# A change to a kernel

A Trainium2 kernel in Tile for eight cores. Each change is traced through the code before it is run; then its result is given, and at the end why.

## The inputs

From the reference program:

~~~python
kernel_name = 'mk_audio_tower_d1_tok_audfeat1024_r4_31e672'
~~~

The reference program's inputs, by name, type and shape, before any split over the cores:

~~~text
x: bfloat16 [32, 375, 80]
L0_tok_W1: bfloat16 [640, 256]
L0_tok_b1: bfloat16 [256]
L0_tok_W2: bfloat16 [256, 256]
L0_tok_b2: bfloat16 [256]
L0_tok_gamma: bfloat16 [256]
L0_tok_beta: bfloat16 [256]
L0_attn_kernel: bfloat16 [3, 16, 256, 64]
L0_attn_WO: bfloat16 [1, 1024, 256]
L0_ffn_shared_up: bfloat16 [1, 256, 1024]
L0_ffn_shared_down: bfloat16 [1, 1024, 256]
L0_ffn_routed_up: bfloat16 [8, 256, 1024]
L0_ffn_routed_down: bfloat16 [8, 1024, 256]
L0_ffn_router_w: bfloat16 [256, 8]
~~~

## The kernel

This version passes the check below. Parts that the changes do not touch are left out, as marked.

~~~python
from contextlib import ExitStack
import concourse.bass as bass
import concourse.tile as tile
from concourse import mybir
BF = mybir.dt.bfloat16
F32 = mybir.dt.float32
ACT = mybir.ActivationFunctionType
ALU = mybir.AluOpType
AX = mybir.AxisListType
B, S, H, D = 4, 93, 16, 64
T = B * S
NO = 11
NB = 8 + NO
POOL_COPIES = (0, 1, 2, 5, 8)
SCATTER_AT = {6: (0,), 7: (1,), 8: (2,), 9: (3,), 11: (4,), 13: (5,), 15: (6,), 17: (7,), 19: (8,)}
COPY_AT = {6: (3,), 7: (4,), 9: (6, 5), 11: (8,), 12: (7,), 13: (9,), 15: (10,)}
NS = NB * 64
F16 = mybir.dt.float16
I32 = mybir.dt.int32
TT = 124
EPS = 1e-5
GROUPS = [list(range(8))]
def input_shard_spec():
    return {"x": (("core_a", "core_b", "hbm"), None, None)}
LIMIT = 40.0
def sync_dep(tc, inst, on, kind=mybir.DependencyClass.Sync):
    tc.add_manual_dep(inst.ins, on.ins.name, mybir.DependencyInfo(kind, mybir.DependencyReason.DATA), reason="order")
def kernel(tc, ins, outs):
# ... lines 29 to 33 left out
    ):
        es = ExitStack()
        ep = es.enter_context(tc.sbuf_pool(name="e", bufs=1))
        x = ins["x"]
        xs = ep.tile([94, B, 320], BF, name="xs")
        nc.vector.memset(xs[64:94, :, 240:320], 0.0)
        nc.sync.dma_start(out=xs[0:93, :, :], in_=x[:, 0:372, :].rearrange("b (j f) d -> j b (f d)", f=4))
        CH = [(0, 107), (107, 107), (214, 106)]
        w1 = ep.tile([107, 3, 2, 256], BF, name="w1")
        W1 = ins["L0_tok_W1"].rearrange("(h r) n -> r h n", h=2)
        vec = ep.tile([4, 256], BF, name="vec")
        w2 = ep.tile([128, 2, 256], BF, name="w2")
        for c, (o, n) in enumerate(CH):
            nc.sync.dma_start(out=w1[0:n, c, :, :], in_=W1[o:o + n])
        nc.scalar.dma_start(out=xs[93:94, :, 0:240], in_=x[:, 372:375, :].rearrange("b f d -> b (f d)").unsqueeze(0))
        for i, nm in enumerate(["L0_tok_b1", "L0_tok_b2", "L0_tok_gamma", "L0_tok_beta"]):
            nc.scalar.dma_start(out=vec[i:i + 1, :], in_=ins[nm].rearrange("(a p) -> a p", a=1))
        nc.scalar.dma_start(out=w2[:], in_=ins["L0_tok_W2"].rearrange("(k p) n -> p k n", p=128))
        nc.scalar.preload_act_table_set("natural_log_exp_and_others")
        wqk = ep.tile([128, 2, 2, 1024], BF, name="wqk")
        wqkv = ep.tile([128, 3, 16, 2, 64], BF, name="wqkv")
        wo = wp.tile([128, 8, 256], BF, name="wo")
        rw = wp.tile([128, 2, 8], BF, name="rw")
        up0 = wp.tile([128, 2, 1024], BF, name="up0")
        dn0 = wp.tile([128, 8, 256], BF, name="dn0")
        wr = wp.tile([128, 8, 4096], BF, name="wr")
        for i in range(3):
            nc.sync.dma_start(out=wqkv[:, i].rearrange("p h k d -> p h (k d)"),
                              in_=ins["L0_attn_kernel"][i].rearrange("h (p k) d -> p h (k d)", k=2))
        def late_loads(after):
            wov = ins["L0_attn_WO"][0].rearrange("(d p two) m -> two d p m", two=2, p=8)
            ds = [nc.sync.dma_start(out=wo[t * 64:(t + 1) * 64, :, :], in_=wov[t]) for t in range(2)]
            ds.append(nc.sync.dma_start(out=rw[:], in_=ins["L0_ffn_router_w"].rearrange("(k p) e -> p k e", p=128)))
            for e in range(9):
                us = ins["L0_ffn_shared_up"][0] if e == 0 else ins["L0_ffn_routed_up"][e - 1]
                dd = ins["L0_ffn_shared_down"][0] if e == 0 else ins["L0_ffn_routed_down"][e - 1]
                ds.append(nc.sync.dma_start(out=up0[:] if e == 0 else wr[:, e - 1, 0:2048].rearrange("p (k f) -> p k f", k=2),
                                            in_=us.rearrange("(k p) f -> p k f", p=128)))
                ds.append(nc.sync.dma_start(out=dn0[:] if e == 0 else wr[:, e - 1, 2048:4096].rearrange("p (k m) -> p k m", k=8),
                                            in_=dd.rearrange("(k p) m -> p k m", p=128)))
            for d in ds:
                sync_dep(tc, d, after)
        identf = wp.tile([128, 128], F32, name="identf")
# ... lines 77 to 79 left out
        ident = wp.tile([128, 128], BF, name="ident")
        nc.vector.tensor_copy(ident[:], identf[:])
        ones = wp.tile([128, 128], BF, name="ones")
        nc.vector.memset(ones[:], 1.0)
        onesm = wp.tile([128, 128], BF, name="onesm")
        nc.vector.memset(onesm[:], 1.0 / 256)
        onesf = wp.tile([128, 1], F32, name="onesf")
        nc.vector.memset(onesf[:], 1.0)
        onesff = wp.tile([128, 128], F32, name="onesff")
        nc.vector.memset(onesff[:], 1.0)
        mhalf = wp.tile([128, 2], F32, name="mhalf")
        nc.vector.memset(mhalf[:], -0.5)
        epsc = wp.tile([128, 1], F32, name="epsc")
        nc.vector.memset(epsc[:], EPS)
        seli = wp.tile([32, 4], I32, name="seli")
        nc.gpsimd.iota(seli[:], [[-1, 4]], base=4, channel_multiplier=1)
        sel = wp.tile([32, 4], F32, name="sel")
        nc.vector.tensor_scalar(out=seli[:], in0=seli[:], scalar1=3, scalar2=None, op0=ALU.bitwise_and)
        nc.vector.tensor_scalar(out=sel[:], in0=seli[:], scalar1=0.0, scalar2=0.125, op0=ALU.is_equal, op1=ALU.mult)
        iotaS = wp.tile([128, NS], F16, name="iotaS")
        io8 = wp.tile([128, 8], F32, name="io8")
        io64 = wp.tile([128, 5], F32, name="io64")
        iob = wp.tile([1, NO], F32, name="iob")
        tri = wp.tile([128, 128], BF, name="tri")
        v = ep.tile([93, B, 16, 65], BF, name="v")
        def more_constants():
            nc.gpsimd.memset(v[:, :, :, 64:65], 1.0)
            nc.gpsimd.iota(iotaS[:], [[1, NS]], base=0, channel_multiplier=0, allow_small_or_imprecise_dtypes=True)
            nc.gpsimd.iota(io8[:], [[1, 8]], base=0, channel_multiplier=0, allow_small_or_imprecise_dtypes=True)
            nc.gpsimd.iota(io64[:], [[64, 5]], base=64, channel_multiplier=0, allow_small_or_imprecise_dtypes=True)
            nc.gpsimd.iota(iob[:], [[1, NO]], base=0, channel_multiplier=0, allow_small_or_imprecise_dtypes=True)
            nc.gpsimd.memset(tri[:], 1.0)
            nc.gpsimd.affine_select(out=tri[:], in_=tri[:], compare_op=ALU.is_gt, fill=0.0, base=0,
                                    pattern=[[1, 128]], channel_multiplier=-1)
        more_constants()
        wsq = ep.tile([128, 2], F32, name="wsq")
        junk = ep.tile([128, 2048], BF, name="junk")
        xT = ep.tile([107, 3, B, 94], BF, name="xT")
        hT = ep.tile([128, 2, T], F32, name="hT")
        hhi = sp.tile([128, 2, T], BF, name="hhi")
        hlo = sp.tile([128, 2, T], BF, name="hlo")
        xn = sp.tile([128, 2, T], BF, name="xn")
        with tc.psum_pool(name="p1", bufs=1) as pp:
            pwm = pp.tile([128, 128], F32, name="pwm")
            def warm(n, after=None):
                for _ in range(n):
                    mm = nc.tensor.matmul(pwm[:], ones[:], ones[:], start=True, stop=True)
                    if after is not None:
                        sync_dep(tc, mm, after)
            warm(34)
            for c, (o, n) in enumerate(CH):
                pt = pp.tile([107, B, 94], BF, name="pt", bufs=2)
# ... lines 132 to 134 left out
            pv = pp.tile([128, 4, 4], BF, name="pv", tag="sm")
# ... lines 136 to 138 left out
            vecT = sp.tile([128, 4, 4], F32, name="vecT")
            nc.vector.tensor_copy(vecT[:], pv[:])
            h1f = ep.tile([128, 2, T], F32, name="h1f")
            h1h = ep.tile([128, 2, T], BF, name="h1h")
            h1l = ep.tile([128, 2, T], BF, name="h1l")
            for m in range(2):
                ph = pp.tile([128, T], F32, name="ph", bufs=2)
# ... lines 146 to 155 left out
            h2 = ep.tile([128, 2, T], F32, name="h2")
            st6 = ep.tile([128, 2, 6], F32, name="st6")
            mv = ep.tile([128, 2, 2], F32, name="mv")
            msm = ep.tile([128, 2], F32, name="msm")
            phs = [pp.tile([128, T], F32, name="ph", bufs=2) for m in range(2)]
# ... lines 161 to 172 left out
            ps4 = pp.tile([4, 128], F32, name="ps4", tag="sm")
            nc.tensor.transpose(ps4[:], mv[:].rearrange("p a b -> p (a b)"), identf[:])
            mine = ep.tile([4, 128], F32, name="mine")
            mi = nc.vector.tensor_copy(mine[:], ps4[:])
            every = ep.tile([32, 128], F32, name="every")
# ... lines 178 to 188 left out
            pg = pp.tile([128, 2, 2], F32, name="pg", tag="sm")
            nc.tensor.matmul(pg[:].rearrange("p a b -> p (a b)"), every[:], sel[:], start=True, stop=True)
            g = ep.tile([128, 2, 2], F32, name="g")
            gi = nc.vector.tensor_copy(g[:], pg[:])
            late_loads(gi)
            warm(30, after=gi)
            var = ep.tile([128, 2], F32, name="var")
            ab = ep.tile([128, 2, 2], F32, name="ab")
# ... lines 197 to 203 left out
            hsq = ep.tile([128, 2, T], BF, name="hsq")
            for m in range(2):
                nc.vector.tensor_scalar(out=hhi[:, m, :], in0=h2[:, m, :], scalar1=ab[:, 0, m:m + 1], scalar2=ab[:, 1, m:m + 1],
                                        op0=ALU.mult, op1=ALU.add)
                nc.scalar.activation(hsq[:, m, :], h2[:, m, :], ACT.Square, scale=ab[:, 0, m:m + 1], bias=ab[:, 1, m:m + 1])
            for m in range(2):
                nc.vector.tensor_scalar(out=hT[:, m, :], in0=h2[:, m, :], scalar1=ab[:, 0, m:m + 1], scalar2=ab[:, 1, m:m + 1],
                                        op0=ALU.mult, op1=ALU.add)
                nc.gpsimd.tensor_tensor(hlo[:, m, :], hT[:, m, :], hhi[:, m, :], ALU.subtract)
            pm = pp.tile([128, T], F32, name="pm")
            pq = pp.tile([128, T], F32, name="pq")
# ... lines 215 to 219 left out
            msq = ep.tile([128, T], F32, name="msq")
            rstd = ep.tile([128, T], F32, name="rstd")
            rstdb = ep.tile([128, T], BF, name="rstdb")
            nc.scalar.activation(msq[:], pm[:], ACT.Square)
            nc.vector.tensor_tensor(rstd[:], pq[:], msq[:], ALU.subtract)
            nc.scalar.activation(rstd[:], rstd[:], ACT.Ln, bias=epsc[:])
            nc.scalar.activation(rstdb[:], rstd[:], ACT.Exp, scale=-0.5)
            cen = ep.tile([128, 2, T], BF, name="cen")
            for m in range(2):
                nc.vector.tensor_tensor(cen[:, m, :], hT[:, m, :], pm[:], ALU.subtract)
            for m in range(2):
                nc.vector.tensor_tensor(xn[:, m, :], cen[:, m, :], rstdb[:], ALU.mult)
        flag = sp.tile([1, 1], I32, name="flag")
        acc = sp.tile([128, 3, 256], F32, name="acc")
        ob = sp.tile([128, 3, 256], BF, name="ob")
        xfb = sp.tile([128, 3, 256], BF, name="xfb")
        xTh = sp.tile([128, 2, T], BF, name="xTh")
        lg = sp.tile([124, 3, 8], F32, name="lg")
        m8 = sp.tile([124, 3, 8], F32, name="m8")
        ix = sp.tile([124, 3, 8], mybir.dt.uint32, name="ix")
        def attn_tiles():
            return (ep.tile([128, 2, 8, T], BF, name="qk"), ep.tile([93, B, 1024], BF, name="an"), ep.tile([128, 8, T], BF, name="attnT"),
                    ep.tile([128, 3, 256], F32, name="xf"), ep.tile([128, 2, T], BF, name="xTl"))
        qk, an, attnT, xf, xTl = attn_tiles()
        with tc.psum_pool(name="p2", bufs=1) as pp:
            def attn_pv(b, q, pT):
                for hv in range(2):
                    po = pp.tile([93, 2, 2, 65], F32, name="po", tag="A", bufs=3)
                    for j in range(2):
                        for par in range(2):
                            jj = q * 4 + hv * 2 + j
                            nc.tensor.matmul(po[:, j, par, :], pT[:, par, hv * 2 + j, :], v[:, b, jj * 2 + par, :], start=True, stop=True)
                    rc = ep.tile([93, 4], F32, name="rc", bufs=2)
                    pf = po[:].rearrange("p a b c -> p (a b) c")
                    nc.vector.reciprocal(rc[:], pf[:, :, 64])
                    h0 = q * 8 + hv * 4
                    nc.vector.tensor_tensor(an[:, b, h0 * 64:h0 * 64 + 256].rearrange("p (h d) -> p h d", d=64), pf[:, :, 0:64],
                                            rc[:].unsqueeze(2).broadcast_to([93, 4, 64]), ALU.mult)
            def attn_tr(b):
                pt = pp.tile([128, 8, 94], BF, name="pt", tag="x", bufs=1)
                for p in range(8):
                    nc.tensor.transpose(pt[:, p, 0:93], an[:, b, p * 128:(p + 1) * 128], ident[0:93, 0:93])
                nc.scalar.copy(attnT[:, :, b * S:(b + 1) * S], pt[:, :, 0:93])
            def ln2_a(t):
                ts = slice(t * TT, (t + 1) * TT)
                ph = pp.tile([124, 256], F32, name="ph", tag="A", bufs=3)
                for p in range(8):
                    nc.tensor.matmul(ph[:], attnT[:, p, ts], wo[:, p, :], start=p == 0, stop=False)
                for src in (hhi, hlo):
                    for m in range(2):
                        nc.tensor.matmul(ph[:, m:256:2], src[:, m, ts], ident[:], start=False, stop=src is hlo and m == 1)
                s6 = ep.tile([124, 6], F32, name="s6", bufs=2)
                m2 = ep.tile([124, 2], F32, name="m2", bufs=2)
                r2 = ep.tile([124, 1], F32, name="r2", bufs=2)
                nc.vector.bn_stats(s6[:], ph[:])
                nc.vector.bn_aggr(m2[:], s6[:])
                nc.scalar.copy(acc[0:124, t, :], ph[:])
                nc.vector.tensor_scalar(out=r2[:], in0=m2[:, 1:2], scalar1=EPS, scalar2=None, op0=ALU.add)
                nc.gpsimd.tensor_tensor(r2[:], r2[:], mhalf[0:124, 0:1], ALU.pow)
                nc.vector.tensor_scalar(out=xf[0:124, t, :], in0=ph[:], scalar1=m2[:, 0:1], scalar2=r2[:],
                                        op0=ALU.subtract, op1=ALU.mult)
                nc.gpsimd.tensor_tensor(acc[0:124, t, :], acc[0:124, t, :], xf[0:124, t, :], ALU.add)
            def ln2_b(t):
                ts = slice(t * TT, (t + 1) * TT)
                px = pp.tile([128, 2, TT], F32, name="px", tag="x", bufs=1)
                for k in range(2):
                    nc.tensor.transpose(px[:, k, :], xf[0:124, t, k * 128:(k + 1) * 128], identf[0:124, 0:124])
                nc.scalar.copy(xTh[:, :, ts], px[:])
                nc.vector.tensor_tensor(xTl[:, :, ts], px[:], xTh[:, :, ts], ALU.subtract)
                nc.scalar.copy(xfb[0:124, t, :], xf[0:124, t, :])
                pl = pp.tile([124, 8], F32, name="pl", tag="A", bufs=3)
                i = 0
                for src in (xTh, xTl):
                    for k in range(2):
                        nc.tensor.matmul(pl[:], src[:, k, ts], rw[:, k, :], start=i == 0, stop=i == 3)
                        i += 1
                nc.vector.tensor_copy(lg[:, t, :], pl[:])
                nc.vector.max(m8[:, t, :], lg[:, t, :])
                nc.vector.max_index(ix[:, t, :], m8[:, t, :], lg[:, t, :])
            def project_qk():
                for j in range(8):
                    for i in range(2):
                        pq = pp.tile([128, T], F32, name="pq", tag="A", bufs=3)
                        for k in range(2):
                            nc.tensor.matmul(pq[:], wqk[:, i, k, j * 128:(j + 1) * 128], xn[:, k, :], start=k == 0, stop=k == 1)
                        (nc.vector.tensor_copy if i else nc.scalar.copy)(qk[:, i, j, :], pq[:])
            project_qk()
            def v_half(b, j):
                pq = pp.tile([93, 512], F32, name="pvv", tag="A", bufs=3)
                for k in range(2):
                    nc.tensor.matmul(pq[:], xn[:, k, b * S:(b + 1) * S], wqkv[:, 2, 8 * j:8 * j + 8, k, :], start=k == 0, stop=k == 1)
                (nc.vector.tensor_copy if j else nc.scalar.copy)(v[:, b, 8 * j:8 * j + 8, 0:64], pq[:].rearrange("p (h d) -> p h d", d=64))
            lastexp = [None]
            scl = ep.tile([128, 1], F32, name="scl")
            def scores(b, q):
                bs = slice(b * S, (b + 1) * S)
                ps = pp.tile([93, 2, 512], F32, name="ps", bufs=2)
                for j in range(4):
                    for par in range(2):
                        rs = slice(par * 64, par * 64 + 64)
                        nc.tensor.matmul(ps[:, par, j * 93:j * 93 + 93], qk[rs, 1, q * 4 + j, bs], qk[rs, 0, q * 4 + j, bs],
                                         start=True, stop=True)
                pT = ep.tile([93, 2, 4, 93], BF, name="pT", bufs=3)
                lastexp[0] = nc.scalar.activation(pT[:].rearrange("p a b c -> p a (b c)"), ps[:, :, 0:372], ACT.Exp, scale=scl[0:93, :])
                return pT
            pw = pp.tile([128, 2], F32, name="pw", tag="x", bufs=1)
            nc.tensor.matmul(pw[:], onesff[:], wsq[:], start=True, stop=True)
            nrm = ep.tile([128, 2], F32, name="nrm")
# ... lines 328 to 334 left out
            for i in range(8):
# ... lines 336 to 340 left out
                if i == 7:
                    ln2_a(0)
                if i >= 1:
# ... lines 344 to 346 left out
            attn_pv(3, 1, pTs.pop(7))
            ln2_a(1)
            attn_tr(3)
            ln2_b(0)
            ln2_a(2)
            ln2_b(1)
            ln2_b(2)
        es.close()
        ep = es.enter_context(tc.sbuf_pool(name="f", bufs=1))
        nc.gpsimd.memset(ob[96:128, :, :], 0.0)
        with tc.psum_pool(name="p4", bufs=1) as pp:
            es2 = ExitStack()
            ET = mybir.EngineType
            es2.enter_context(tc.manual_schedule(engines={ET.PE, ET.Activation, ET.DVE, ET.Pool}))
            gs = ep.tile([128, 8, T], BF, name="gs")
            def shared_up(f):
                pu = pp.tile([128, 512], F32, name="pu", tag="u", bufs=2)
                for k in range(2):
                    nc.tensor.matmul(pu[:, 0:T], up0[:, k, f * 128:(f + 1) * 128], xTh[:, k, :], start=k == 0, stop=k == 1)
                nc.scalar.activation(gs[:, f, :], pu[:, 0:T], ACT.Gelu)
            for f in range(4):
                shared_up(f)
            ixf = ep.tile([124, 3, 2], F32, name="ixf")
            nc.vector.tensor_copy(ixf[:], ix[:, :, 0:2])
            oh = ep.tile([124, 3, 2, 8], F32, name="oh")
            nc.vector.tensor_tensor(oh[:], io8[0:124, :].unsqueeze(1).unsqueeze(1).broadcast_to([124, 3, 2, 8]),
                                    ixf[:].unsqueeze(3).broadcast_to([124, 3, 2, 8]), ALU.is_equal)
            mk = ep.tile([124, 3, 8], BF, name="mk")
            nc.vector.tensor_tensor(mk[:], oh[:, :, 0, :], oh[:, :, 1, :], ALU.add)
            pc = pp.tile([128, 8], F32, name="pc", tag="d", bufs=2)
            for t in range(3):
                nc.tensor.matmul(pc[:], ones[0:124, :], mk[:, t, :], start=t == 0, stop=t == 2)
            pq = pp.tile([124, 3, 8], F32, name="pq", tag="d", bufs=2)
# ... lines 380 to 385 left out
            cmp = ep.tile([128, 8, 5], F32, name="cmp")
            nc.vector.tensor_tensor(cmp[:], pc[:].unsqueeze(2).broadcast_to([128, 8, 5]),
                                    io64[:].unsqueeze(1).broadcast_to([128, 8, 5]), ALU.is_gt)
            nb = ep.tile([128, 8], F32, name="nb")
            nc.vector.tensor_reduce(nb[:], cmp[:], AX.X, ALU.add)
            en = ep.tile([128, 8], F32, name="en")
            nc.vector.tensor_tensor_scan(en[:], onesf[:].broadcast_to([128, 8]), nb[:], 0.0, ALU.mult, ALU.add)
            st = ep.tile([128, 8], F32, name="st")
            nc.vector.tensor_tensor(st[:], en[:], nb[:], ALU.subtract)
            nc.vector.tensor_tensor(st[:], st[:], io8[:], ALU.subtract)
            nc.vector.tensor_scalar(out=st[:], in0=st[:], scalar1=64.0, scalar2=448.0, op0=ALU.mult, op1=ALU.add)
            sb = ep.tile([124, 3, 8], F32, name="sb")
            nc.vector.scalar_tensor_tensor(out=sb[:], in0=pq[:], scalar=64.0,
                                           in1=st[0:124, :].unsqueeze(1).broadcast_to([124, 3, 8]), op0=ALU.is_ge, op1=ALU.mult)
            nc.vector.tensor_tensor(sb[:], sb[:], pq[:], ALU.add)
            nc.vector.scalar_tensor_tensor(out=sb[:], in0=io8[0:124, :].unsqueeze(1).broadcast_to([124, 3, 8]), scalar=64.0,
                                           in1=sb[:], op0=ALU.mult, op1=ALU.add)
            nc.vector.tensor_tensor(oh[:], oh[:], sb[:].unsqueeze(2).broadcast_to([124, 3, 2, 8]), ALU.mult)
            sl = ep.tile([124, 3, 2], F32, name="sl")
            nc.vector.tensor_reduce(sl[:], oh[:], AX.X, ALU.add)
            pa = [pp.tile([124, 256], F32, name=f"pa{t}", tag="o", bufs=3) for t in range(3)]
# ... lines 407 to 409 left out
            G = ep.tile([124, 3, NS], BF, name="G")
            xg = ep.tile([128, 2, NS], BF, name="xg")
            HALF = [(0, 512, 512), (512, 704, 352)]
            def one_hot(o, n):
                for t in range(3):
                    ga = ep.tile([124, 704], BF, name="ga", bufs=2)
                    gb = ep.tile([124, 704], BF, name="gb", bufs=2)
                    nc.vector.tensor_scalar(out=ga[:, 0:n], in0=iotaS[0:124, o:o + n], scalar1=sl[:, t, 0:1], scalar2=None, op0=ALU.is_equal)
                    nc.vector.tensor_scalar(out=gb[:, 0:n], in0=iotaS[0:124, o:o + n], scalar1=sl[:, t, 1:2], scalar2=None, op0=ALU.is_equal)
                    nc.vector.tensor_tensor(G[:, t, o:o + n], ga[:, 0:n], gb[:, 0:n], ALU.add)
            def gather(o, n, w):
                for oc in range(o, o + n, w):
                    for m in range(2):
                        pg = pp.tile([128, 512], F32, name="pg", tag="d", bufs=2)
                        for t in range(3):
                            nc.tensor.matmul(pg[:, 0:w], xfb[0:124, t, m * 128:(m + 1) * 128], G[:, t, oc:oc + w], start=t == 0, stop=t == 2)
                        (nc.vector.tensor_copy if m else nc.scalar.copy)(xg[:, m, oc:oc + w], pg[:, 0:w])
            one_hot(*HALF[0][0:2])
            ce = ep.tile([1, NO, 8], F32, name="ce")
            nc.vector.tensor_tensor(ce[:], iob[:].unsqueeze(2).broadcast_to([1, NO, 8]),
                                    en[0:1, :].unsqueeze(1).broadcast_to([1, NO, 8]), ALU.is_ge)
            be = ep.tile([1, NO], F32, name="be")
            nc.vector.tensor_reduce(be[:], ce[:], AX.X, ALU.add)
            bi = ep.tile([1, NO], I32, name="bi")
            nc.vector.tensor_scalar(out=bi[:], in0=be[:], scalar1=7.0, scalar2=None, op0=ALU.min)
            gather(*HALF[0])
            ex = ep.tile([124, 3, 8], F32, name="ex")
            dn_ = ep.tile([124, 3, 8], F32, name="dn_")
            sm = ep.tile([124, 3], F32, name="sm")
            gt = ep.tile([124, 3, 2], F32, name="gt")
            nc.vector.tensor_tensor(ex[:], m8[:], m8[:, :, 0:1].broadcast_to([124, 3, 8]), ALU.subtract)
            nc.scalar.activation(ex[:], ex[:], ACT.Tanh, scale=0.5)
            one_hot(*HALF[1][0:2])
            nc.vector.tensor_scalar(out=dn_[:], in0=ex[:], scalar1=-1.0, scalar2=1.0, op0=ALU.mult, op1=ALU.add)
            nc.vector.reciprocal(dn_[:], dn_[:])
            nc.vector.scalar_tensor_tensor(out=ex[:], in0=ex[:], scalar=1.0, in1=dn_[:], op0=ALU.add, op1=ALU.mult)
            nc.vector.tensor_reduce(sm[:], ex[:], AX.X, ALU.add)
            nc.vector.reciprocal(sm[:], sm[:])
            nc.vector.tensor_tensor(gt[:], ex[:, :, 0:2], sm[:].unsqueeze(2).broadcast_to([124, 3, 2]), ALU.mult)
            dl = ep.tile([124, 3, 2], F32, name="dl")
            ab2 = ep.tile([124, 3, 2], F32, name="ab2")
            nc.vector.tensor_tensor(dl[:, :, 0], sl[:, :, 1], sl[:, :, 0], ALU.subtract)
            nc.vector.tensor_tensor(dl[:, :, 1], gt[:, :, 1], gt[:, :, 0], ALU.subtract)
            nc.vector.reciprocal(dl[:, :, 0], dl[:, :, 0])
            nc.vector.tensor_tensor(ab2[:, :, 0], dl[:, :, 0], dl[:, :, 1], ALU.mult)
            nc.vector.tensor_tensor(ab2[:, :, 1], ab2[:, :, 0], sl[:, :, 0], ALU.mult)
            nc.vector.tensor_tensor(ab2[:, :, 1], gt[:, :, 0], ab2[:, :, 1], ALU.subtract)
            Gg = ep.tile([124, 3, NS], BF, name="Gg")
            def gate_lines(i):
                o, n, _ = HALF[i // 3]
                t = i % 3
                li = ep.tile([124, 704], BF, name="li", bufs=2)
                nc.scalar.activation(li[:, 0:n], iotaS[0:124, o:o + n], ACT.Identity, scale=ab2[:, t, 0:1], bias=ab2[:, t, 1:2])
                nc.vector.tensor_tensor(Gg[:, t, o:o + n], li[:, 0:n], G[:, t, o:o + n], ALU.mult)
            wbs = {}
            def copy_weights(o):
                onp = o in POOL_COPIES
                et, eng = (ET.Pool, nc.gpsimd) if onp else (ET.DVE, nc.vector)
                wc = ep.tile([128, 4096], BF, name="wcp" if onp else "wcv", bufs=3)
                _, (ev,) = nc.values_load_multi_w_load_instructions(
                    bi[0:1, o:o + 1], engines=[et], min_val=0, max_val=7,
                    skip_runtime_bounds_check_because="the value was clamped to 7 and counts from 0")
                eng.tensor_copy(wc[:], wr[:, ev, :])
                wbs[o] = wc
            g1s, yTs = {}, {}
            def weights(b):
                return wr[:, b, :] if b < 8 else wbs[b - 8][:]
            def block_up(b):
                wb = weights(b)
                pu = pp.tile([128, 8, 64], F32, name="pub", tag="u", bufs=2)
                for f in range(8):
                    for k in range(2):
                        nc.tensor.matmul(pu[:, f, :], wb[:, k * 1024 + f * 128:k * 1024 + (f + 1) * 128], xg[:, k, b * 64:b * 64 + 64],
                                         start=k == 0, stop=k == 1)
                g1s[b] = ep.tile([128, 8, 64], BF, name="g1", bufs=3)
                nc.scalar.activation(g1s[b][:], pu[:], ACT.Gelu)
            def block_down(b):
                wb = weights(b)
                pd = pp.tile([128, 2, 64], F32, name="pd", tag="d", bufs=2)
                for m in range(2):
                    for f in range(8):
                        nc.tensor.matmul(pd[:, m, :], wb[:, 2048 + f * 256 + m * 128:2048 + f * 256 + (m + 1) * 128], g1s[b][:, f, :],
                                         start=f == 0, stop=f == 7)
                if b % 2 == 0:
                    yTs[b // 2] = ep.tile([128, 2, 128], BF, name="yT", bufs=3)
                nc.vector.tensor_copy(yTs[b // 2][:, :, b % 2 * 64:b % 2 * 64 + 64], pd[:])
            def scatter(i):
                n = min(128, NS - i * 128)
                pt = pp.tile([128, 5, 128], BF, name="pt", tag="x", bufs=1)
                for t in range(3):
                    nc.tensor.transpose(pt[0:n, t, 0:TT], Gg[:, t, i * 128:i * 128 + n], ident[0:124, 0:124])
                for m in range(2):
                    nc.tensor.transpose(pt[0:n, 3 + m, :], yTs[i][:, m, 0:n], ident[:])
                ST = ep.tile([128, 3, TT], BF, name="ST", bufs=3)
                nc.scalar.copy(ST[0:n], pt[0:n, 0:3, 0:TT])
                y = ep.tile([128, 2, 128], BF, name="y", bufs=3)
                nc.vector.tensor_copy(y[0:n], pt[0:n, 3:5, :])
                return ST, y
            def combine(i, STy):
                ST, y = STy
                n = min(128, NS - i * 128)
                for t in range(3):
                    nc.tensor.matmul(pa[t][:], ST[0:n, t, :], y[0:n].rearrange("p a b -> p (a b)"), start=False, stop=i == 9)
# ... lines 513 to 515 left out
            for b in range(NB + 1):
                if b < NB:
                    block_up(b)
                if b == 2:
                    gather(*HALF[1])
                if b >= 1:
                    block_down(b - 1)
                for i in list(ys):
# ... lines 524 to 526 left out
                if 3 <= b < 9:
                    gate_lines(b - 3)
# ... lines 529 to 537 left out
        with tc.If(fl > 0):
            ep = es.enter_context(tc.sbuf_pool(name="z", bufs=1))
            with tc.psum_pool(name="pz", bufs=1) as pp:
                wqk = ep.tile([128, 2, 2, 1024], BF, name="wqk")
                wqkv = ep.tile([128, 3, 16, 2, 64], BF, name="wqkv")
                v = ep.tile([93, B, 16, 65], BF, name="v")
# ... lines 544 to 552 left out
                for b in range(B):
# ... lines 554 to 556 left out
                    for q in range(2):
                        ps = pp.tile([93, 2, 512], F32, name="ps", bufs=2)
                        mx = ep.tile([93, 2, 4], F32, name="mx")
                        pe = ep.tile([93, 2, 4, 93], BF, name="pe")
# ... lines 561 to 571 left out
                        pt = pp.tile([93, 8, 94], BF, name="fpt", tag="x", bufs=1)
                        pT = ep.tile([93, 2, 4, 93], BF, name="pT", bufs=2)
# ... lines 574 to 580 left out
                for t in range(3):
                    ln2_a(t)
                    ln2_b(t)
                ixf = ep.tile([124, 3, 2], F32, name="ixf")
                nc.vector.tensor_copy(ixf[:], ix[:, :, 0:2])
                oh = ep.tile([124, 3, 2, 8], F32, name="oh")
                nc.vector.tensor_tensor(oh[:], io8[0:124, :].unsqueeze(1).unsqueeze(1).broadcast_to([124, 3, 2, 8]),
                                        ixf[:].unsqueeze(3).broadcast_to([124, 3, 2, 8]), ALU.is_equal)
                gd = ep.tile([124, 3, 8], F32, name="gd")
                ex = ep.tile([124, 3, 8], F32, name="ex")
                sm = ep.tile([124, 3], F32, name="sm")
# ... lines 592 to 598 left out
                for e in range(9):
                    wu = up0[:].rearrange("p k f -> p (k f)") if e == 0 else wr[:, e - 1, 0:2048]
                    wd = dn0[:].rearrange("p f m -> p (f m)") if e == 0 else wr[:, e - 1, 2048:4096]
                    g1 = ep.tile([128, 8, T], BF, name="g1", bufs=2)
                    for f in range(8):
                        pu = pp.tile([128, 2, 512], F32, name="ps", bufs=2)
# ... lines 605 to 608 left out
                    for t in range(3):
                        pd = pp.tile([124, 256], F32, name="pd", tag="A", bufs=3)
# ... lines 611 to 618 left out
        allo = sp.tile([128, 8, 768], BF, name="allo")
# ... lines 620 to 627 left out
~~~

## The check

Each version is built for the chip and then run in the instruction-level simulator with its race detector on. The run must end, and the outputs must be finite and agree with the reference within bounds. A version can fail by a data race, a semaphore race, a deadlock, NaN or inf, wrong values, a read of memory that it has not written, or a refusal by the build. The simulator fills memory that was never written with NaN and refuses most reads of bytes that still belong to an earlier tile. Tile gives a tile its slot at its first write; tiles of one tag take their slots in the order in which the code first writes them, while other ready work may be reordered; a deadlock over slots is found when the kernel is built.

## Change 1, to the kernel above

~~~diff
--- before.py
+++ after.py
@@ -12,7 +12,7 @@
 NO = 11
 NB = 8 + NO
 POOL_COPIES = (0, 1, 2, 5, 8)
-SCATTER_AT = {6: (0,), 7: (1,), 8: (2,), 9: (3,), 11: (4,), 13: (5,), 15: (6,), 17: (7,), 19: (8,)}
+SCATTER_AT = {9: (0,), 10: (1,), 11: (2,), 12: (3,), 13: (4,), 14: (5,), 15: (6,), 17: (7,), 19: (8,)}
 COPY_AT = {6: (3,), 7: (4,), 9: (6, 5), 11: (8,), 12: (7,), 13: (9,), 15: (10,)}
 NS = NB * 64
 F16 = mybir.dt.float16
@@ -43,12 +43,10 @@
         W1 = ins["L0_tok_W1"].rearrange("(h r) n -> r h n", h=2)
         vec = ep.tile([4, 256], BF, name="vec")
         w2 = ep.tile([128, 2, 256], BF, name="w2")
-        for c, (o, n) in enumerate(CH):
-            nc.sync.dma_start(out=w1[0:n, c, :, :], in_=W1[o:o + n])
+        nc.scalar.dma_start(out=w1[0:107, 0:2, :, :], in_=W1[0:214].rearrange("(c r) h n -> r c h n", c=2))
+        nc.sync.dma_start(out=w1[0:106, 2, :, :], in_=W1[214:320])
         nc.scalar.dma_start(out=xs[93:94, :, 0:240], in_=x[:, 372:375, :].rearrange("b f d -> b (f d)").unsqueeze(0))
-        for i, nm in enumerate(["L0_tok_b1", "L0_tok_b2", "L0_tok_gamma", "L0_tok_beta"]):
-            nc.scalar.dma_start(out=vec[i:i + 1, :], in_=ins[nm].rearrange("(a p) -> a p", a=1))
-        nc.scalar.dma_start(out=w2[:], in_=ins["L0_tok_W2"].rearrange("(k p) n -> p k n", p=128))
+        nc.sync.dma_start(out=w2[:], in_=ins["L0_tok_W2"].rearrange("(k p) n -> p k n", p=128))
         nc.scalar.preload_act_table_set("natural_log_exp_and_others")
         wqk = ep.tile([128, 2, 2, 1024], BF, name="wqk")
         wqkv = ep.tile([128, 3, 16, 2, 64], BF, name="wqkv")
@@ -77,6 +75,8 @@
         nc.gpsimd.memset(identf[:], 0.0)
         nc.gpsimd.affine_select(out=identf[:], in_=identf[:], compare_op=ALU.not_equal, fill=1.0, base=0,
                                 pattern=[[-1, 128]], channel_multiplier=1)
+        for i, nm in enumerate(["L0_tok_b1", "L0_tok_b2", "L0_tok_gamma", "L0_tok_beta"]):
+            nc.gpsimd.dma_start(out=vec[i:i + 1, :], in_=ins[nm].rearrange("(a p) -> a p", a=1))
         ident = wp.tile([128, 128], BF, name="ident")
         nc.vector.tensor_copy(ident[:], identf[:])
         ones = wp.tile([128, 128], BF, name="ones")
@@ -107,7 +107,7 @@
             nc.gpsimd.iota(iotaS[:], [[1, NS]], base=0, channel_multiplier=0, allow_small_or_imprecise_dtypes=True)
             nc.gpsimd.iota(io8[:], [[1, 8]], base=0, channel_multiplier=0, allow_small_or_imprecise_dtypes=True)
             nc.gpsimd.iota(io64[:], [[64, 5]], base=64, channel_multiplier=0, allow_small_or_imprecise_dtypes=True)
-            nc.gpsimd.iota(iob[:], [[1, NO]], base=0, channel_multiplier=0, allow_small_or_imprecise_dtypes=True)
+            nc.gpsimd.iota(iob[:], [[1, NO]], base=7, channel_multiplier=0, allow_small_or_imprecise_dtypes=True)
             nc.gpsimd.memset(tri[:], 1.0)
             nc.gpsimd.affine_select(out=tri[:], in_=tri[:], compare_op=ALU.is_gt, fill=0.0, base=0,
                                     pattern=[[1, 128]], channel_multiplier=-1)
@@ -126,7 +126,7 @@
                     mm = nc.tensor.matmul(pwm[:], ones[:], ones[:], start=True, stop=True)
                     if after is not None:
                         sync_dep(tc, mm, after)
-            warm(34)
+            warm(42)
             for c, (o, n) in enumerate(CH):
                 pt = pp.tile([107, B, 94], BF, name="pt", bufs=2)
                 for b in range(B):
@@ -186,12 +186,13 @@
             for i in range(2):
                 sq = nc.scalar.activation(junk[:], wqkv[:, i].rearrange("p h k d -> p (h k d)"), ACT.Square, accum_out=wsq[:, i:i + 1])
                 sync_dep(tc, sq, rl, mybir.DependencyClass.NoSync)
+            warm(14, after=mi)
             pg = pp.tile([128, 2, 2], F32, name="pg", tag="sm")
             nc.tensor.matmul(pg[:].rearrange("p a b -> p (a b)"), every[:], sel[:], start=True, stop=True)
             g = ep.tile([128, 2, 2], F32, name="g")
             gi = nc.vector.tensor_copy(g[:], pg[:])
             late_loads(gi)
-            warm(30, after=gi)
+            warm(38, after=gi)
             var = ep.tile([128, 2], F32, name="var")
             ab = ep.tile([128, 2, 2], F32, name="ab")
             nc.vector.tensor_tensor(var[:], g[:, :, 0], g[:, :, 0], ALU.mult)
@@ -205,10 +206,14 @@
             for m in range(2):
                 nc.vector.tensor_scalar(out=hhi[:, m, :], in0=h2[:, m, :], scalar1=ab[:, 0, m:m + 1], scalar2=ab[:, 1, m:m + 1],
                                         op0=ALU.mult, op1=ALU.add)
-                nc.scalar.activation(hsq[:, m, :], h2[:, m, :], ACT.Square, scale=ab[:, 0, m:m + 1], bias=ab[:, 1, m:m + 1])
+            nc.scalar.activation(hsq[:, 0, :], h2[:, 0, :], ACT.Square, scale=ab[:, 0, 0:1], bias=ab[:, 1, 0:1])
+            nc.vector.tensor_tensor(hsq[:, 1, :], hhi[:, 1, :], hhi[:, 1, :], ALU.mult)
             for m in range(2):
-                nc.vector.tensor_scalar(out=hT[:, m, :], in0=h2[:, m, :], scalar1=ab[:, 0, m:m + 1], scalar2=ab[:, 1, m:m + 1],
-                                        op0=ALU.mult, op1=ALU.add)
+                if m == 0:
+                    nc.scalar.activation(hT[:, m, :], h2[:, m, :], ACT.Identity, scale=ab[:, 0, m:m + 1], bias=ab[:, 1, m:m + 1])
+                else:
+                    nc.vector.tensor_scalar(out=hT[:, m, :], in0=h2[:, m, :], scalar1=ab[:, 0, m:m + 1], scalar2=ab[:, 1, m:m + 1],
+                                            op0=ALU.mult, op1=ALU.add)
                 nc.gpsimd.tensor_tensor(hlo[:, m, :], hT[:, m, :], hhi[:, m, :], ALU.subtract)
             pm = pp.tile([128, T], F32, name="pm")
             pq = pp.tile([128, T], F32, name="pq")
@@ -220,15 +225,17 @@
             msq = ep.tile([128, T], F32, name="msq")
             rstd = ep.tile([128, T], F32, name="rstd")
             rstdb = ep.tile([128, T], BF, name="rstdb")
-            nc.scalar.activation(msq[:], pm[:], ACT.Square)
-            nc.vector.tensor_tensor(rstd[:], pq[:], msq[:], ALU.subtract)
-            nc.scalar.activation(rstd[:], rstd[:], ACT.Ln, bias=epsc[:])
-            nc.scalar.activation(rstdb[:], rstd[:], ACT.Exp, scale=-0.5)
             cen = ep.tile([128, 2, T], BF, name="cen")
+            HV = [slice(0, 186), slice(186, 372)]
+            for hs in HV:
+                nc.scalar.activation(msq[:, hs], pm[:, hs], ACT.Square)
+                nc.vector.tensor_tensor(rstd[:, hs], pq[:, hs], msq[:, hs], ALU.subtract)
+                nc.scalar.activation(rstd[:, hs], rstd[:, hs], ACT.Ln, bias=epsc[:])
+                nc.scalar.activation(rstdb[:, hs], rstd[:, hs], ACT.Exp, scale=-0.5)
             for m in range(2):
                 nc.vector.tensor_tensor(cen[:, m, :], hT[:, m, :], pm[:], ALU.subtract)
-            for m in range(2):
-                nc.vector.tensor_tensor(xn[:, m, :], cen[:, m, :], rstdb[:], ALU.mult)
+            for hs in HV:
+                nc.vector.tensor_tensor(xn[:, :, hs], cen[:, :, hs], rstdb[:, hs].unsqueeze(1).broadcast_to([128, 2, 186]), ALU.mult)
         flag = sp.tile([1, 1], I32, name="flag")
         acc = sp.tile([128, 3, 256], F32, name="acc")
         ob = sp.tile([128, 3, 256], BF, name="ob")
@@ -260,26 +267,29 @@
                 for p in range(8):
                     nc.tensor.transpose(pt[:, p, 0:93], an[:, b, p * 128:(p + 1) * 128], ident[0:93, 0:93])
                 nc.scalar.copy(attnT[:, :, b * S:(b + 1) * S], pt[:, :, 0:93])
-            def ln2_a(t):
+            m2s, r2s, phs2 = {}, {}, {}
+            def ln2_mm(t):
                 ts = slice(t * TT, (t + 1) * TT)
-                ph = pp.tile([124, 256], F32, name="ph", tag="A", bufs=3)
-                for p in range(8):
-                    nc.tensor.matmul(ph[:], attnT[:, p, ts], wo[:, p, :], start=p == 0, stop=False)
+                ph = phs2[t] = pp.tile([124, 256], F32, name="ph", tag="A", bufs=3)
                 for src in (hhi, hlo):
                     for m in range(2):
-                        nc.tensor.matmul(ph[:, m:256:2], src[:, m, ts], ident[:], start=False, stop=src is hlo and m == 1)
+                        nc.tensor.matmul(ph[:, m:256:2], src[:, m, ts], ident[:], start=src is hhi and m == 0, stop=False)
+                for p in range(8):
+                    nc.tensor.matmul(ph[:], attnT[:, p, ts], wo[:, p, :], start=False, stop=p == 7)
+            def ln2_stats(t):
                 s6 = ep.tile([124, 6], F32, name="s6", bufs=2)
-                m2 = ep.tile([124, 2], F32, name="m2", bufs=2)
-                r2 = ep.tile([124, 1], F32, name="r2", bufs=2)
-                nc.vector.bn_stats(s6[:], ph[:])
+                m2 = m2s[t] = ep.tile([124, 2], F32, name="m2", bufs=3)
+                r2 = r2s[t] = ep.tile([124, 1], F32, name="r2", bufs=3)
+                nc.vector.bn_stats(s6[:], phs2[t][:])
                 nc.vector.bn_aggr(m2[:], s6[:])
-                nc.scalar.copy(acc[0:124, t, :], ph[:])
                 nc.vector.tensor_scalar(out=r2[:], in0=m2[:, 1:2], scalar1=EPS, scalar2=None, op0=ALU.add)
                 nc.gpsimd.tensor_tensor(r2[:], r2[:], mhalf[0:124, 0:1], ALU.pow)
-                nc.vector.tensor_scalar(out=xf[0:124, t, :], in0=ph[:], scalar1=m2[:, 0:1], scalar2=r2[:],
+            def ln2_xf(t):
+                nc.vector.tensor_scalar(out=xf[0:124, t, :], in0=phs2[t][:], scalar1=m2s[t][:, 0:1], scalar2=r2s[t][:],
                                         op0=ALU.subtract, op1=ALU.mult)
+                nc.scalar.copy(acc[0:124, t, :], phs2[t][:])
                 nc.gpsimd.tensor_tensor(acc[0:124, t, :], acc[0:124, t, :], xf[0:124, t, :], ALU.add)
-            def ln2_b(t):
+            def ln2_tr(t):
                 ts = slice(t * TT, (t + 1) * TT)
                 px = pp.tile([128, 2, TT], F32, name="px", tag="x", bufs=1)
                 for k in range(2):
@@ -287,6 +297,8 @@
                 nc.scalar.copy(xTh[:, :, ts], px[:])
                 nc.vector.tensor_tensor(xTl[:, :, ts], px[:], xTh[:, :, ts], ALU.subtract)
                 nc.scalar.copy(xfb[0:124, t, :], xf[0:124, t, :])
+            def ln2_lg(t):
+                ts = slice(t * TT, (t + 1) * TT)
                 pl = pp.tile([124, 8], F32, name="pl", tag="A", bufs=3)
                 i = 0
                 for src in (xTh, xTl):
@@ -338,19 +350,36 @@
                 v_half(b, q)
                 if i in (3, 5, 7):
                     attn_tr(b - 1)
-                if i == 7:
-                    ln2_a(0)
-                if i >= 1:
+                if 1 <= i < 7:
                     attn_pv((i - 1) // 2, (i - 1) % 2, pTs.pop(i - 1))
             pre = nc.scalar.preload_act_table_set("gelu_and_others")
             sync_dep(tc, pre, lastexp[0], mybir.DependencyClass.NoSync)
-            attn_pv(3, 1, pTs.pop(7))
-            ln2_a(1)
-            attn_tr(3)
-            ln2_b(0)
-            ln2_a(2)
-            ln2_b(1)
-            ln2_b(2)
+            with tc.manual_schedule(engines={mybir.EngineType.PE, mybir.EngineType.Activation, mybir.EngineType.DVE, mybir.EngineType.Pool}):
+                def fill(n):
+                    pf = pp.tile([93, 2, 512], F32, name="ps", bufs=2)
+                    for _ in range(n):
+                        nc.tensor.matmul(pf[:, 0, 0:128], ones[:, 0:93], ones[:], start=True, stop=True)
+                attn_pv(3, 0, pTs.pop(6))
+                attn_pv(3, 1, pTs.pop(7))
+                ln2_mm(0)
+                ln2_stats(0)
+                attn_tr(3)
+                ln2_mm(1)
+                ln2_stats(1)
+                ln2_xf(0)
+                ln2_mm(2)
+                ln2_tr(0)
+                ln2_stats(2)
+                ln2_xf(1)
+                fill(6)
+                ln2_lg(0)
+                ln2_tr(1)
+                ln2_xf(2)
+                fill(6)
+                ln2_lg(1)
+                ln2_tr(2)
+                fill(10)
+                ln2_lg(2)
         es.close()
         ep = es.enter_context(tc.sbuf_pool(name="f", bufs=1))
         nc.gpsimd.memset(ob[96:128, :, :], 0.0)
@@ -388,18 +417,17 @@
                                     io64[:].unsqueeze(1).broadcast_to([128, 8, 5]), ALU.is_gt)
             nb = ep.tile([128, 8], F32, name="nb")
             nc.vector.tensor_reduce(nb[:], cmp[:], AX.X, ALU.add)
+            ni = ep.tile([128, 8], F32, name="ni")
             en = ep.tile([128, 8], F32, name="en")
-            nc.vector.tensor_tensor_scan(en[:], onesf[:].broadcast_to([128, 8]), nb[:], 0.0, ALU.mult, ALU.add)
+            nc.vector.tensor_tensor_scan(en[:], onesf[:].broadcast_to([128, 8]), nb[:], 7.0, ALU.mult, ALU.add)
+            nc.vector.tensor_tensor(ni[:], nb[:], io8[:], ALU.add)
             st = ep.tile([128, 8], F32, name="st")
-            nc.vector.tensor_tensor(st[:], en[:], nb[:], ALU.subtract)
-            nc.vector.tensor_tensor(st[:], st[:], io8[:], ALU.subtract)
-            nc.vector.tensor_scalar(out=st[:], in0=st[:], scalar1=64.0, scalar2=448.0, op0=ALU.mult, op1=ALU.add)
+            nc.vector.tensor_tensor(st[:], en[:], ni[:], ALU.subtract)
             sb = ep.tile([124, 3, 8], F32, name="sb")
             nc.vector.scalar_tensor_tensor(out=sb[:], in0=pq[:], scalar=64.0,
                                            in1=st[0:124, :].unsqueeze(1).broadcast_to([124, 3, 8]), op0=ALU.is_ge, op1=ALU.mult)
-            nc.vector.tensor_tensor(sb[:], sb[:], pq[:], ALU.add)
-            nc.vector.scalar_tensor_tensor(out=sb[:], in0=io8[0:124, :].unsqueeze(1).broadcast_to([124, 3, 8]), scalar=64.0,
-                                           in1=sb[:], op0=ALU.mult, op1=ALU.add)
+            nc.vector.tensor_tensor(sb[:], sb[:], io8[0:124, :].unsqueeze(1).broadcast_to([124, 3, 8]), ALU.add)
+            nc.vector.scalar_tensor_tensor(out=sb[:], in0=sb[:], scalar=64.0, in1=pq[:], op0=ALU.mult, op1=ALU.add)
             nc.vector.tensor_tensor(oh[:], oh[:], sb[:].unsqueeze(2).broadcast_to([124, 3, 2, 8]), ALU.mult)
             sl = ep.tile([124, 3, 2], F32, name="sl")
             nc.vector.tensor_reduce(sl[:], oh[:], AX.X, ALU.add)
@@ -409,14 +437,14 @@
                     nc.tensor.matmul(pa[t][:], gs[:, f, t * TT:(t + 1) * TT], dn0[:, f, :], start=f == 0, stop=False)
             G = ep.tile([124, 3, NS], BF, name="G")
             xg = ep.tile([128, 2, NS], BF, name="xg")
-            HALF = [(0, 512, 512), (512, 704, 352)]
-            def one_hot(o, n):
-                for t in range(3):
-                    ga = ep.tile([124, 704], BF, name="ga", bufs=2)
-                    gb = ep.tile([124, 704], BF, name="gb", bufs=2)
-                    nc.vector.tensor_scalar(out=ga[:, 0:n], in0=iotaS[0:124, o:o + n], scalar1=sl[:, t, 0:1], scalar2=None, op0=ALU.is_equal)
-                    nc.vector.tensor_scalar(out=gb[:, 0:n], in0=iotaS[0:124, o:o + n], scalar1=sl[:, t, 1:2], scalar2=None, op0=ALU.is_equal)
-                    nc.vector.tensor_tensor(G[:, t, o:o + n], ga[:, 0:n], gb[:, 0:n], ALU.add)
+            PARTS = [(0, 256, 256), (256, 256, 256), (512, 704, 352)]
+            def one_hot(part, t):
+                o, n, _ = PARTS[part]
+                ga = ep.tile([124, 704], BF, name="ga", bufs=2)
+                gb = ep.tile([124, 704], BF, name="gb", bufs=2)
+                nc.vector.tensor_scalar(out=ga[:, 0:n], in0=iotaS[0:124, o:o + n], scalar1=sl[:, t, 0:1], scalar2=None, op0=ALU.is_equal)
+                nc.vector.tensor_scalar(out=gb[:, 0:n], in0=iotaS[0:124, o:o + n], scalar1=sl[:, t, 1:2], scalar2=None, op0=ALU.is_equal)
+                nc.vector.tensor_tensor(G[:, t, o:o + n], ga[:, 0:n], gb[:, 0:n], ALU.add)
             def gather(o, n, w):
                 for oc in range(o, o + n, w):
                     for m in range(2):
@@ -424,7 +452,10 @@
                         for t in range(3):
                             nc.tensor.matmul(pg[:, 0:w], xfb[0:124, t, m * 128:(m + 1) * 128], G[:, t, oc:oc + w], start=t == 0, stop=t == 2)
                         (nc.vector.tensor_copy if m else nc.scalar.copy)(xg[:, m, oc:oc + w], pg[:, 0:w])
-            one_hot(*HALF[0][0:2])
+            for part in range(2):
+                for t in range(3):
+                    one_hot(part, t)
+                gather(*PARTS[part])
             ce = ep.tile([1, NO, 8], F32, name="ce")
             nc.vector.tensor_tensor(ce[:], iob[:].unsqueeze(2).broadcast_to([1, NO, 8]),
                                     en[0:1, :].unsqueeze(1).broadcast_to([1, NO, 8]), ALU.is_ge)
@@ -432,31 +463,30 @@
             nc.vector.tensor_reduce(be[:], ce[:], AX.X, ALU.add)
             bi = ep.tile([1, NO], I32, name="bi")
             nc.vector.tensor_scalar(out=bi[:], in0=be[:], scalar1=7.0, scalar2=None, op0=ALU.min)
-            gather(*HALF[0])
             ex = ep.tile([124, 3, 8], F32, name="ex")
             dn_ = ep.tile([124, 3, 8], F32, name="dn_")
             sm = ep.tile([124, 3], F32, name="sm")
             gt = ep.tile([124, 3, 2], F32, name="gt")
             nc.vector.tensor_tensor(ex[:], m8[:], m8[:, :, 0:1].broadcast_to([124, 3, 8]), ALU.subtract)
             nc.scalar.activation(ex[:], ex[:], ACT.Tanh, scale=0.5)
-            one_hot(*HALF[1][0:2])
-            nc.vector.tensor_scalar(out=dn_[:], in0=ex[:], scalar1=-1.0, scalar2=1.0, op0=ALU.mult, op1=ALU.add)
-            nc.vector.reciprocal(dn_[:], dn_[:])
-            nc.vector.scalar_tensor_tensor(out=ex[:], in0=ex[:], scalar=1.0, in1=dn_[:], op0=ALU.add, op1=ALU.mult)
-            nc.vector.tensor_reduce(sm[:], ex[:], AX.X, ALU.add)
-            nc.vector.reciprocal(sm[:], sm[:])
-            nc.vector.tensor_tensor(gt[:], ex[:, :, 0:2], sm[:].unsqueeze(2).broadcast_to([124, 3, 2]), ALU.mult)
-            dl = ep.tile([124, 3, 2], F32, name="dl")
             ab2 = ep.tile([124, 3, 2], F32, name="ab2")
-            nc.vector.tensor_tensor(dl[:, :, 0], sl[:, :, 1], sl[:, :, 0], ALU.subtract)
-            nc.vector.tensor_tensor(dl[:, :, 1], gt[:, :, 1], gt[:, :, 0], ALU.subtract)
-            nc.vector.reciprocal(dl[:, :, 0], dl[:, :, 0])
-            nc.vector.tensor_tensor(ab2[:, :, 0], dl[:, :, 0], dl[:, :, 1], ALU.mult)
-            nc.vector.tensor_tensor(ab2[:, :, 1], ab2[:, :, 0], sl[:, :, 0], ALU.mult)
-            nc.vector.tensor_tensor(ab2[:, :, 1], gt[:, :, 0], ab2[:, :, 1], ALU.subtract)
+            def gate_lines_setup():
+                nc.vector.tensor_scalar(out=dn_[:], in0=ex[:], scalar1=-1.0, scalar2=1.0, op0=ALU.mult, op1=ALU.add)
+                nc.vector.reciprocal(dn_[:], dn_[:])
+                nc.vector.scalar_tensor_tensor(out=ex[:], in0=ex[:], scalar=1.0, in1=dn_[:], op0=ALU.add, op1=ALU.mult)
+                nc.vector.tensor_reduce(sm[:], ex[:], AX.X, ALU.add)
+                nc.vector.reciprocal(sm[:], sm[:])
+                nc.vector.tensor_tensor(gt[:], ex[:, :, 0:2], sm[:].unsqueeze(2).broadcast_to([124, 3, 2]), ALU.mult)
+                dl = ep.tile([124, 3, 2], F32, name="dl")
+                nc.vector.tensor_tensor(dl[:, :, 0], sl[:, :, 1], sl[:, :, 0], ALU.subtract)
+                nc.vector.tensor_tensor(dl[:, :, 1], gt[:, :, 1], gt[:, :, 0], ALU.subtract)
+                nc.vector.reciprocal(dl[:, :, 0], dl[:, :, 0])
+                nc.vector.tensor_tensor(ab2[:, :, 0], dl[:, :, 0], dl[:, :, 1], ALU.mult)
+                nc.vector.tensor_tensor(ab2[:, :, 1], ab2[:, :, 0], sl[:, :, 0], ALU.mult)
+                nc.vector.tensor_tensor(ab2[:, :, 1], gt[:, :, 0], ab2[:, :, 1], ALU.subtract)
             Gg = ep.tile([124, 3, NS], BF, name="Gg")
             def gate_lines(i):
-                o, n, _ = HALF[i // 3]
+                o, n = ((0, 512), (512, 704))[i // 3]
                 t = i % 3
                 li = ep.tile([124, 704], BF, name="li", bufs=2)
                 nc.scalar.activation(li[:, 0:n], iotaS[0:124, o:o + n], ACT.Identity, scale=ab2[:, t, 0:1], bias=ab2[:, t, 1:2])
@@ -516,16 +546,20 @@
             for b in range(NB + 1):
                 if b < NB:
                     block_up(b)
-                if b == 2:
-                    gather(*HALF[1])
+                if b == 5:
+                    gather(*PARTS[2])
                 if b >= 1:
                     block_down(b - 1)
+                if b < 3:
+                    one_hot(2, b)
+                if b == 3:
+                    gate_lines_setup()
                 for i in list(ys):
                     combine(i, ys.pop(i))
                 for i in SCATTER_AT.get(b, ()):
                     ys[i] = scatter(i)
-                if 3 <= b < 9:
-                    gate_lines(b - 3)
+                if 5 <= b < 11:
+                    gate_lines(b - 5)
                 for o in COPY_AT.get(b, ()):
                     copy_weights(o)
             ys[9] = scatter(9)
@@ -579,8 +613,11 @@
                         attn_pv(b, q, pT)
                     attn_tr(b)
                 for t in range(3):
-                    ln2_a(t)
-                    ln2_b(t)
+                    ln2_mm(t)
+                    ln2_stats(t)
+                    ln2_xf(t)
+                    ln2_tr(t)
+                    ln2_lg(t)
                 ixf = ep.tile([124, 3, 2], F32, name="ixf")
                 nc.vector.tensor_copy(ixf[:], ix[:, :, 0:2])
                 oh = ep.tile([124, 3, 2, 8], F32, name="oh")
~~~

### Trace

1. Inventory, in diff order.
- `SCATTER_AT`: scatters 0 to 5 move to trips b = 9 to 14.
- Loads: `w1` chunks 0 and 1 become one scalar-queue DMA, chunk 2 and `w2` go on sync, and `vec` goes on the gpsimd queue.
- `iob` base becomes 7. The `warm` counts change, and a new `warm(14, after=mi)` appears.
- LN1: `hsq` half 1 goes to Vector, `hT` half 0 to Scalar; `msq`, `rstd`, `rstdb` and `xn` are split into 186-column halves.
- `ln2_a`/`ln2_b` become five functions; the matmul order in `ph` is reversed; the tail gets a manual schedule with `fill` on tag `ps`.
- Routing: scan seed 7.0, new `ni`, rescaled `st` and `sb`.
- `PARTS` replaces `HALF`; `one_hot`, `gather`, `gate_lines_setup` and `gate_lines` move inside the block loop.
- The fallback calls the five functions.

2. Loads. `W1` is [320, 2, 256]. `W1[0:214]` with c=2 gives [107, 2, 2, 256], which matches `w1[0:107, 0:2]`; row c*107+r lands at partition r, chunk c, as `CH` needs. Rows 214 to 319 are 106 partitions of chunk 2. The source has four dims; the Trainium skill does not say whether that count is refused, so this stays open. `vec` is plain and has equal dtypes, so the software queue may carry it.

3. LN1. `hsq[:, 1, :]` is now the square of `hhi`, already rounded to bf16 and written just above: a small rounding change. The slices 0:186 and 186:372 cover T = 372. `cen` is complete over both m before the `xn` loop, and the broadcast of `rstdb` gives [128, 2, 186]. All closed.

4. `ph` accumulation. The first matmul now has `start=src is hhi and m == 0` and writes only even columns. Do odd columns pick up stale data? The Trainium skill's page on PSUM states that a first matmul clears the written bits of the whole 2 KiB bank over its quadrants. The m=1 matmul therefore finds clear bits on the odd columns and overwrites; its hlo partner adds, and the eight `wo` matmuls add over all 256 columns. This is sound.

5. Tail slots. Tag `A` has three: after the four `po` tiles come ph0, ph1, ph2, pl0, pl1, pl2. ph0 is released by `ln2_xf(0)`, ph1 by `ln2_xf(1)`, ph2 by `ln2_xf(2)`; each is written before the `ln2_lg` concerned. `r2` and `m2` have three slots for three trips. pT 6 and 7 are held to the end while `bufs=3`, and pT 5 is consumed at i = 6. `fill` takes a `ps` slot freed by an exp. No cycle here.

6. Routing arithmetic. Old `st` was 64*(cum - nb - io8) + 448; new `st` is cum + 7 - nb - io8, one 64th of it. New `sb` is 64*((pq>=64)*st + io8) + pq, the same value. `ce` compares iob+7 with cum+7, also unchanged.

7. Gate order. `one_hot(2, b)` runs at b = 0, 1, 2 and `gather(*PARTS[2])` at b = 5, after `block_up(5)`. Blocks 0 to 7 read columns below 512, so block 8 is the first to need it. `gate_lines` 0 to 2 run at b = 5 to 7, before scatter 0 at b = 9; 3 to 5 run at b = 8 to 10, before scatter 4 at b = 13. Data order holds.

8. `yT` slots, with the delayed scatters. `block_down` keeps `yTs[b // 2] = ep.tile([128, 2, 128], BF, name="yT", bufs=3)`, and trip b calls `block_down(b - 1)`.
- yT0 is first written at trip 1, yT1 at 3, yT2 at 5, yT3 at 7.
- The reader of yT0 is `nc.tensor.transpose(pt[0:n, 3 + m, :], yTs[i][:, m, 0:n], ident[:])` in `scatter(0)`.
- In the old table that stood at trip 6, one trip before yT3's write. It now stands at trip 9.

So at trip 7 the Vector copy `nc.vector.tensor_copy(yTs[b // 2][...], pd[:])` for block 6 finds three slots held by yT0, yT1 and yT2, and must await the tensor-engine transposes of trip 9.

9. Can the tensor engine reach trip 9's scatter meanwhile? Everything is under `manual_schedule` for PE, Activation, DVE and Pool, so code order holds on those engines. Tag `d` has `bufs=2`. Block 6's `pd` is unread while the Vector copy waits; block 7's `pd` may take the other slot at trip 8, but its copy is behind the stuck one on Vector. At trip 9, `block_down(8)` precedes `scatter(0)` and needs a third `pd`, hence the release of block 6's. The cycle is: copy of block 6, then yT0's slot, then transposes of `scatter(0)`, then matmuls of `block_down(8)` earlier on PE, then block 6's `pd` slot, then the copy of block 6. It closes with no timing involved.

10. Does another line break it? No hunk touches the `yT` or `pd` allocation, and `scatter` is called only from the table in trips 0 to 19. Vector has another obstacle of the same kind: in `scatter(0)` the `y` copy also lies behind the stuck copy. Nothing releases yT0 early.

11. Remaining places. The fallback calls mm, stats, xf, tr, lg in sequence per t, and its slots turn over as before. `ni` adds 32 bytes per partition.

12. Weighing. The four-dim load is an unsettled build question; the arithmetic and PSUM bits close. The `yT` cycle is certain on every schedule: three slots, a fourth tile at trip 7, first release at trip 9. The forecast is that the build finds a deadlock over slots.

Verdict before the run: it deadlocks (chance of passing: 4 in 100).

### Result

The version deadlocked.

~~~text
concourse.bass_interp.DeadlockException: Deadlock detected!
Tile wcp_1608 (needed by I-1612, InstTensorCopy from kernel.py::502) is waiting for a slot of tag 'wcp' (without tag= or offset=, a tile's tag is its name) of pool 'f' (bufs=3); all of that tag's slots are held by wcp_1148, wcp_1153, wcp_1158.
Tile yT_1502 (needed by I-1503, InstTensorCopy from kernel.py::525) is waiting for a slot of tag 'yT' (without tag= or offset=, a tile's tag is its name) of pool 'f' (bufs=3); all of that tag's slots are held by yT_1223, yT_1308, yT_1416.
Tile pd_1571 (needed by I-1572, InstMatmult from kernel.py::521) is waiting for a slot of tag 'd' of pool 'p4' (bufs=2); all of that tag's slots are held by pd_1485, pd_1531.
If the tiles on a line above must be live at the same time, raise bufs= for their tag or give some of them another tag.
Core 0, ins I-1506, InstTensorTensor from kernel.py::493 deadlocked waiting for instruction I-1503, InstTensorCopy from kernel.py::525 to start in instruction I-1506
Core 0, ins I-1509, InstTensorLoad from kernel.py::499 deadlocked waiting for instruction I-1506, InstTensorTensor from kernel.py::493 to start in instruction I-1509
Core 0, ins I-1511, InstTensorCopy from kernel.py::502 deadlocked waiting for instruction I-1509, InstTensorLoad from kernel.py::499 to start in instruction I-1511
Core 0, ins I-1548, InstTensorCopy from kernel.py::525 deadlocked waiting for instruction I-1511, InstTensorCopy from kernel.py::502 to start in instruction I-1548
Core 0, ins I-1551, InstTensorTensor from kernel.py::493 deadlocked waiting for instruction I-1548, InstTensorCopy from kernel.py::525 to start in instruction I-1551
Core 0, ins I-1573, InstMatmult from kernel.py::521 deadlocked waiting for instruction I-1572, InstMatmult from kernel.py::521 to start in instruction I-1573
Core 0, ins I-1574, InstMatmult from kernel.py::521 deadlocked waiting for instruction I-1573, InstMatmult from kernel.py::521 to start in instruction I-1574
[cut]
~~~

## Trying a fix

Steps 8 and 9 found this fault: yT_1502 waits for yT_1223, yT_1308, yT_1416, and pd_1571 for pd_1485, pd_1531. wcp_1608 waits behind them. A repair must hold yT0 to yT4 together, because trip 9 writes yT4 before `scatter(0)`; five slots keep the new table.

~~~diff
--- before.py
+++ after.py
@@ -522,5 +522,5 @@
                                          start=f == 0, stop=f == 7)
                 if b % 2 == 0:
-                    yTs[b // 2] = ep.tile([128, 2, 128], BF, name="yT", bufs=3)
+                    yTs[b // 2] = ep.tile([128, 2, 128], BF, name="yT", bufs=5)
                 nc.vector.tensor_copy(yTs[b // 2][:, :, b % 2 * 64:b % 2 * 64 + 64], pd[:])
             def scatter(i):
~~~

With five slots, yT5 at trip 11 reuses the one that `scatter(0)` frees at trip 9, and each later tile also finds an earlier release. The `wcp` slots then turn over after `block_down(8)` and `block_down(9)`. Two more slots cost 1024 bytes per partition, which a count of the printed tiles leaves room for. The four-dim `w1` load and a numerical fault that the deadlock hid remain the main risks. Chance of passing: 85 in 100.

The patched version was refused by the build.

~~~text
ValueError: Unable to balance aps with more than 3 dims for APs w1_106 and L0_tok_W1 with shapes [107, 4, 1, 256] and [107, 2, 2, 256]; aps [[1536, 107], [256, 4], [1, 1], [1, 256]] and [[256, 107], [27392, 2], [81920, 2], [1, 256]]
Generated at kernel.py:46
ant_traceback:   File "test.py", line 543, in test_kernel
_ret = kernel(tc, ins, outs)
File "kernel.py", line 46, in kernel
nc.scalar.dma_start(out=w1[0:107, 0:2, :, :], in_=W1[0:214].rearrange("(c r) h n -> r c h n", c=2))
I-109: ACT DMACopy out=[sym_ap(w1_106)] in=[sym_ap(L0_tok_W1)] queue=qActDynamicHW mode=Copy oob_is_err=True cce_op=AluOpType.bypass single_packet=False ant_dge_precooked=False  update:S[DMAHW0_88]+=16 layer=timed_kernel
~~~

### A second try, on top of the first

The first fault is gone: the message names no slot, and the build reaches another fault that the deadlock hid. It refuses the transfer at kernel.py:46, which step 2 left open. `w1_106` balances to [107, 4, 1, 256], but `L0_tok_W1` steps 256, 27392 (107 rows of 256), 81920 (320 rows of 256) and 1. No two neighbouring source dims merge, so four remain, and the message says that more than 3 cannot be balanced. Change 1 set this off by joining chunks 0 and 1. A repair must drop the chunk dim from each transfer. One transfer per chunk leaves row, half and column, as in the passing kernel, and stays on the scalar queue as the change intended. The third chunk and `w2` already have three dims.

~~~diff
--- before.py
+++ after.py
@@ -44,5 +44,6 @@
         vec = ep.tile([4, 256], BF, name="vec")
         w2 = ep.tile([128, 2, 256], BF, name="w2")
-        nc.scalar.dma_start(out=w1[0:107, 0:2, :, :], in_=W1[0:214].rearrange("(c r) h n -> r c h n", c=2))
+        for c, (o, n) in enumerate(CH[0:2]):
+            nc.scalar.dma_start(out=w1[0:n, c, :, :], in_=W1[o:o + n])
         nc.sync.dma_start(out=w1[0:106, 2, :, :], in_=W1[214:320])
         nc.scalar.dma_start(out=xs[93:94, :, 0:240], in_=x[:, 372:375, :].rearrange("b f d -> b (f d)").unsqueeze(0))
~~~

Each of the two transfers has the shape that the passing kernel already built, and together they fill the same bytes of `w1`, so the refusal should go. The patch adds one transfer on the scalar queue and no tile. The schedule is kept by five `yT` slots. What remains is a wrong value or a race that neither build stage could show; steps 3, 4, 6 and 7 hold against that. Chance of passing: 90 in 100.

The patched version passed the check.

The run confirms the split `w1` load and the five `yT` slots together; the patched version was not run on a chip. The patch cures both faults for the check and gives up only the joined transfer and 1024 bytes per partition. Two words are too strong. "A repair must hold yT0 to yT4 together": by the code four slots would do, since the transposes of `scatter(0)` wait for nothing behind yT4's write. "A repair must drop the chunk dim": one transfer per half also has three dims.

## Why change 1 failed

Tile's slot rule, which the first message shows, decides the first fault: when all slots of its tag are held, a first write waits until an earlier tile of that tag is released. In the first kernel `scatter(0)` at trip 6 preceded yT3's write, so three slots were enough.

The second rule comes from the build's refusal: a transfer cannot be balanced if a side of it needs more than three dims after merging, as the source does here. In the first kernel each transfer of the `CH` loop carried one chunk, so its source had only row, half and column.

On a chip. The build stops while the instructions are being ordered, so no program exists and nothing reaches a chip.

The trace in hindsight. The deadlock forecast was right; steps 8 and 9 decided it. Step 10 is false in "`scatter` is called only from the table": `ys[9] = scatter(9)` follows the loop, and the table holds scatters 0 to 8; the cycle is untouched. Step 10 also calls the `y` copy in `scatter(0)` "another obstacle of the same kind", which is false: that copy reads `pt`, and yT0 is released by the transposes written before it. Step 1 is false in saying `gather` and `gate_lines` "move inside the block loop": the loop already had `gather(*HALF[1])` at trip 2 and `gate_lines(b - 3)`. Step 5 says that `fill` takes a `ps` slot freed by an exp; with two slots that is false for the third `fill`, which takes the slot of the first. No cycle follows, since only matmuls earlier on PE hold that slot.

Step 9's in-order claim for `manual_schedule` rested on a guess about the builder, which the printed wait chain supports. The four-dim doubt of step 2 is settled by the first try's run: the build refuses that load.

To carry over. When a consumer is moved to a later trip of an in-order loop, count the tiles of its input tag that are first written and not yet released before it runs, and compare with `bufs`. Then check whether the release sits behind work that itself waits for the stalled writer, here for a `pd` slot that the writer has yet to free. When transfers are joined into one, count the dims that remain after merging on both sides; a first refusal can hide a second.
